# A change to a kernel

A Trainium2 kernel in Tile for eight cores. Each change is traced through the code before it is run; then its result is given, and at the end why.

## The inputs

From the reference program:

~~~python
kernel_name = 'mk_seq_postln_d2_jaxref_r4_33772b'
~~~

The reference program's inputs, by name, type and shape, before any split over the cores:

~~~text
L0_attn_x: bfloat16 [4, 1024, 256]
L0_attn_W_in: bfloat16 [1024, 256]
L0_attn_conv_w: bfloat16 [512, 1, 4]
L0_attn_conv_b: bfloat16 [512]
L0_attn_W_x: bfloat16 [96, 512]
L0_attn_W_dt: bfloat16 [512, 64]
L0_attn_b_dt: bfloat16 [512]
L0_attn_A_log: bfloat16 [512, 16]
L0_attn_W_out: bfloat16 [256, 512]
L0_ffn_w1: bfloat16 [1024, 256]
L0_ffn_b1: bfloat16 [1024]
L0_ffn_w2: bfloat16 [256, 1024]
L0_ffn_b2: bfloat16 [256]
L1_attn_Wq: bfloat16 [256, 256]
L1_attn_Wk: bfloat16 [256, 256]
L1_attn_Wv: bfloat16 [256, 256]
L1_attn_Wo: bfloat16 [256, 256]
L1_attn_bo: bfloat16 [256]
L1_ffn_router_W: bfloat16 [256, 15]
L1_ffn_router_b: bfloat16 [15]
L1_ffn_sW1: bfloat16 [256, 256]
L1_ffn_sb1: bfloat16 [256]
L1_ffn_sW2: bfloat16 [256, 256]
L1_ffn_sb2: bfloat16 [256]
L1_ffn_eW1: bfloat16 [15, 256, 256]
L1_ffn_eb1: bfloat16 [15, 256]
L1_ffn_eW2: bfloat16 [15, 256, 256]
L1_ffn_eb2: bfloat16 [15, 256]
~~~

## The kernel

This version passes the check below.

~~~python
import numpy as np
import ml_dtypes
import concourse.bass as bass
import concourse.tile as tile
from concourse import mybir
from concourse.libnrt import PhysicalAddress, get_dma_mask_from_physical, logical_to_physical_core_id
f32 = mybir.dt.float32
bf = mybir.dt.bfloat16
A = mybir.ActivationFunctionType
ALU = mybir.AluOpType
AX = mybir.AxisListType
f16 = mybir.dt.float16
NEG = -1.0e30
EPS = 1e-5
DVE_C = ()
SAFE = 75.0
FILL = 1900
FILL_T = 1400
TW = 2560
def input_shard_spec():
    return {
        "L0_attn_x": (("core_a", "core_b"), None, None),
        "L0_attn_W_dt": ("hbm", None),
        "L0_attn_b_dt": ("hbm",),
        "L0_attn_A_log": ("hbm", None),
    }
def _tables():
    a = np.arange(128)[:, None]
    b = np.arange(128)[None, :]
    t = np.zeros((2, 128, 20, 128), np.float32)
    for p in range(2):
        tri = np.where(a <= b, 0.0, NEG)
        band = np.where((a <= b) & (a >= b - 64), 0.0, NEG)
        prev = np.where(a >= b + 64, 0.0, NEG)
        for v in range(2):
            t[p, :, v] = tri
            t[p, :, 2 + v] = 0.0 if p == 1 else NEG
            t[p, :, 4 + v] = band
            t[p, :, 6 + v] = prev
            t[p, :, 8 + v] = band
            t[p, :, 10 + v] = prev if p == 1 else NEG
        t[p, :, 12] = tri.T
        t[p, :, 13] = band.T
        t[p, :, 14] = 0.0 if p == 1 else NEG
        t[p, :, 15] = prev.T
        t[p, :, 16] = prev.T if p == 1 else NEG
        t[p, :, 17] = 1.0
        h = np.arange(128) // 16
        t[p, :, 18, 0] = np.where(h % 2 == 0, 0.25, 0.0)
        t[p, :, 18, 1] = np.where(h % 2 == 1, 0.25, 0.0)
        for i in range(8):
            t[p, :, 18, 8 + i] = h == i
    oh = np.zeros((128, 16, 128), np.float32)
    for e in range(16):
        oh[e, e, :] = 1.0
    bft = ml_dtypes.bfloat16
    return np.eye(128, dtype=np.float32).astype(bft), t.astype(bft), oh.astype(bft)
def kernel(tc, ins, outs):
    nc = tc.nc
    idn, tabs, onehot = _tables()
    id_d = nc.inline_tensor(idn, "idn")
    tab_d = nc.inline_tensor(tabs, "tabs")
    oh_d = nc.inline_tensor(onehot, "onehot")
    out = outs[0]
    x_in = ins["L0_attn_x"]
    bc_d = nc.dram_tensor("bc_scratch", [32, 1024], f16)
    from contextlib import ExitStack
    with ExitStack() as st:
        st.enter_context(nc.allow_low_precision("16-bit operands, fp32 accumulation"))
        cst = st.enter_context(tc.sbuf_pool(name="cst", bufs=1))
        wk = st.enter_context(tc.sbuf_pool(name="wk", bufs=2))
        nat = st.enter_context(tc.sbuf_pool(name="nat", bufs=1))
        pp = st.enter_context(tc.psum_pool(name="pp", bufs=1))
        mam = st.enter_context(tc.sbuf_pool(name="mam", bufs=1))
        fst = ExitStack()
        fr = fst.enter_context(tc.sbuf_pool(name="fr", bufs=1))
        PB = {"mm": 3, "yacc": 1, "acc": 2, "S": 2}
        def ptile(tag, shape=(128, 512), dt=f32):
            return pp.tile(list(shape), dt, name=tag, tag=tag, bufs=PB[tag])
        def act_copy(o, i):
            nc.scalar.activation(o, i, A.Copy)
        def dve_copy(o, i):
            nc.vector.tensor_copy(o, i)
        ET = mybir.EngineType
        cols = [0.0]
        def mm_(o_, lhsT, rhs, **kw):
            n_ = 1
            for d_ in rhs.shape[1:]:
                n_ *= d_
            cols[0] += n_ * rhs.shape[0] / 128.0
            nc.tensor.matmul(o_, lhsT=lhsT, rhs=rhs, **kw)
        zt = cst.tile([128, 512], bf, name="zt")
        nc.vector.memset(zt[:], 0.0)
        def filler(o_, n, start):
            for i in range(n):
                mm_(o_, lhsT=zt[:, 0:128], rhs=zt[:], start=start, stop=start)
        def fill_to(o_, target, start=False):
            while cols[0] < target:
                filler(o_, 1, start)
            cols[0] = 0.0
        st.enter_context(tc.manual_schedule(engines={ET.PE, ET.Activation, ET.DVE, ET.Pool, ET.SP}))
        identt = cst.tile([128, 128], bf, name="identt")
        ident = identt[:]
        identh = cst.tile([128, 128], f16, name="identh")
        win = fr.tile([128, 6, 256], bf, name="win")
        W_in = ins["L0_attn_W_in"]
        xn = fr.tile([128, 8, 256], bf, name="xn")
        cw = cst.tile([128, 4, 4], bf, name="cw")
        cb = cst.tile([128, 4], bf, name="cb")
        wx = fr.tile([96, 512], bf, name="wx")
        alog = cst.tile([128, 2, 16], bf, name="alog")
        wdt = fr.tile([128, 2, 64], bf, name="wdt")
        bdt = cst.tile([128, 2], bf, name="bdt")
        wout = nat.tile([128, 2, 512], bf, name="wout")
        xown = cst.tile([128, 4, 256], bf, name="xown")
        tab = cst.tile([128, 20, 128], bf, name="tab")
        w1n = nat.tile([128, 8, 256], bf, name="w1n")
        w2n = nat.tile([128, 2, 1024], bf, name="w2n")
        qkvo_n = nat.tile([128, 4, 2, 256], bf, name="qkvo_n")
        rows = cst.tile([128, 1024 + 256 * 4 + 16], bf, name="rows")
        eb1 = cst.tile([128, 256], bf, name="eb1")
        rw = cst.tile([128, 2, 15], bf, name="rw")
        oh = cst.tile([128, 16, 128], bf, name="oh")
        eb2 = cst.tile([128, 256], bf, name="eb2")
        ew = {}
        def x_load(eng, a, n):
            eng.dma_start(out=xn[:, a:a + n, :], in_=x_in[0, a * 128:(a + n) * 128, :].rearrange("(b p) h -> p b h", p=128))
        nc.scalar.dma_start(out=ident, in_=id_d[:, :])
        nc.sync.dma_start(out=win[:, 0:4, :], in_=W_in[0:512, :].rearrange("(t p) h -> p t h", p=128))
        x_load(nc.scalar, 0, 2)
        nc.sync.dma_start(out=cw[:], in_=ins["L0_attn_conv_w"].rearrange("(t p) o k -> p t (o k)", p=128))
        nc.scalar.dma_start(out=cb[:], in_=ins["L0_attn_conv_b"].rearrange("(t p) -> p t", p=128))
        nc.sync.dma_start(out=wx[:], in_=ins["L0_attn_W_x"][:, :])
        nc.scalar.dma_start(out=alog[:], in_=ins["L0_attn_A_log"].rearrange("(t p) n -> p t n", p=128))
        nc.sync.dma_start(out=wdt[:], in_=ins["L0_attn_W_dt"].rearrange("(t p) r -> p t r", p=128))
        nc.scalar.dma_start(out=bdt[:], in_=ins["L0_attn_b_dt"].rearrange("(t p) -> p t", p=128))
        x_load(nc.sync, 2, 6)
        nc.sync.dma_start(out=w1n[:], in_=ins["L0_ffn_w1"].rearrange("(t p) d -> p t d", p=128))
        nc.sync.dma_start(out=w2n[:], in_=ins["L0_ffn_w2"].rearrange("(t p) d -> p t d", p=128))
        par_s = nc.sync.partition_id() % 2
        par_v = nc.vector.partition_id() % 2
        nc.sync.dma_start(out=win[:, 4:6, :], in_=W_in[bass.ds(par_s * 256 + 512, 256), :].rearrange("(t p) h -> p t h", p=128))
        woi = ins["L0_attn_W_out"].rearrange("(t p) d -> p t d", p=128)
        ro = {}
        def loads_a():
            for s_, off in ((0, par_s * 256), (1, (1 - par_s) * 256)):
                nc.sync.dma_start(out=wout[:, :, s_ * 256:(s_ + 1) * 256], in_=woi[:, :, bass.ds(off, 256)])
            for i, nm in enumerate(("Wq", "Wk", "Wv", "Wo")):
                nc.sync.dma_start(out=qkvo_n[:, i], in_=ins["L1_attn_" + nm].rearrange("(t p) d -> p t d", p=128))
            nc.sync.dma_start(out=xown[:], in_=x_in[0, :, :].rearrange("(j two p) h -> two p j h", p=128, two=2)[bass.ds(par_s, 1), :, :, :].rearrange("o p j h -> p (o j) h"))
            nc.sync.dma_start(out=tab[:], in_=tab_d[bass.ds(par_s, 1), :, :, :].rearrange("o p a b -> p (o a) b"))
            pos = 0
            for nm, src, n in (("b1", ins["L0_ffn_b1"], 1024), ("b2", ins["L0_ffn_b2"], 256), ("bo", ins["L1_attn_bo"], 256),
                               ("sb2", ins["L1_ffn_sb2"], 256), ("rb", ins["L1_ffn_router_b"], 15)):
                nc.sync.dma_start(out=rows[0:1, pos:pos + n], in_=src.rearrange("(o n) -> o n", o=1))
                ro[nm] = rows[:, pos:pos + n]
                pos += n if n != 15 else 16
        def loads_b():
            nc.sync.dma_start(out=rw[:], in_=ins["L1_ffn_router_W"].rearrange("(t p) e -> p t e", p=128))
            nc.sync.dma_start(out=oh[:], in_=oh_d[:, :, :])
            nc.sync.dma_start(out=eb1[0:15, :], in_=ins["L1_ffn_eb1"][:, :])
            nc.sync.dma_start(out=eb1[15:16, :], in_=ins["L1_ffn_sb1"].rearrange("(o n) -> o n", o=1))
            nc.sync.dma_start(out=eb2[0:15, :], in_=ins["L1_ffn_eb2"][:, :])
        def loads_c():
            fst.close()
            late = st.enter_context(tc.sbuf_pool(name="late", bufs=1, reuse_waits="tile"))
            ew[1] = late.tile([128, 16, 2, 256], bf, name="ew1")
            ew[2] = late.tile([128, 16, 2, 256], bf, name="ew2")
            qzs.append(late.tile([128, 4, 2, 2, 128], f16, name="qz1"))
            nc.gpsimd.memset(qzs[1][:], 0.0)
            for dst, a_, b_ in ((ew[1], "eW1", "sW1"), (ew[2], "eW2", "sW2")):
                nc.sync.dma_start(out=dst[:, 0:15].rearrange("p e t h -> p (e t) h"), in_=ins["L1_ffn_" + a_].rearrange("e (t p) h -> p (e t) h", p=128))
                nc.sync.dma_start(out=dst[:, 15], in_=ins["L1_ffn_" + b_].rearrange("(t p) h -> p t h", p=128))
        ones_row = tab[:, 17, :]
        def transpose_to(dst, srcs, width=128, eng=dve_copy, parts=128, tag="mm"):
            dt = srcs[0].dtype
            ps = ptile(tag, (128, len(srcs), 128), dt)
            idt = ident if dt == bf else identh[:]
            for i, s in enumerate(srcs):
                w = s.shape[0]
                nc.tensor.transpose(ps[0:s.shape[1], i, 0:w], s, idt[0:w, 0:w])
            def fin(e=None):
                (e or eng)(dst, ps[0:parts, :, 0:width])
            if eng is None:
                return fin
            fin()
        half = cst.tile([128, 1], f32, name="half")
        xT = fr.tile([128, 2, 8, 128], bf, name="xT")
        winT = fr.tile([128, 2, 6, 128], bf, name="winT")
        wxT = fr.tile([128, 4, 96], bf, name="wxT")
        wdtT = fr.tile([64, 2, 128], bf, name="wdtT")
        cdiag = fr.tile([128, 4, 4, 128], bf, name="cdiag")
        cwf = cst.tile([128, 4, 4], f32, name="cwf")
        cbf = cst.tile([128, 4], f32, name="cbf")
        bdtf = cst.tile([128, 2], f32, name="bdtf")
        Aneg = cst.tile([128, 2, 16], f32, name="Aneg")
        xs = fr.tile([128, 4, 1028], f16, name="xs")
        xc = fr.tile([128, 4, 1024], f16, name="xc")
        res = cst.tile([128, 2, 1024], f16, name="res")
        xd = fr.tile([96, 1024], f16, name="xd")
        delta = cst.tile([128, 2, 1024], f32, name="delta")
        du = cst.tile([128, 2, 1024], f16, name="du")
        xTf = xT[:].rearrange("p k b l -> p k (b l)")
        def xs_mm(t, a, n, eng):
            ps = ptile("mm", (128, n))
            for k in range(2):
                mm_(ps[:], lhsT=winT[:, k, t, :], rhs=xTf[:, k, a:a + n], start=k == 0, stop=k == 1)
            eng(xs[:, t, 3 + a:3 + a + n], ps[:])
        def conv_mm(t, a, n, tag="mm"):
            ps = ptile(tag, (128, n))
            for k in range(4):
                mm_(ps[:], lhsT=cdiag[:, t, k, :], rhs=xs[:, t, a + k:a + k + n], start=k == 0, stop=k == 3)
            nc.scalar.activation(xc[:, t, a:a + n], ps[:], A.Silu, bias=cbf[:, t:t + 1])
        def xdbl_mm(a, n):
            ps = ptile("acc", (128, n))
            for t in range(4):
                mm_(ps[0:96, :], lhsT=wxT[:, t, :], rhs=xc[:, t, a:a + n], start=t == 0, stop=t == 3)
            nc.vector.tensor_copy(xd[:, a:a + n], ps[0:96, :])
            nc.sync.dma_start(out=bc_d[:, a:a + n], in_=xd[64:96, a:a + n])
        def delta_mm(t, a, n):
            ps = ptile("mm", (128, n))
            mm_(ps[:], lhsT=wdtT[:, t, :], rhs=xd[0:64, a:a + n], start=True, stop=True)
            nc.scalar.activation(delta[:, t, a:a + n], ps[:], A.Softplus, bias=bdtf[:, t:t + 1])
        def du_mul(t, a, n):
            nc.vector.tensor_tensor(du[:, t, a:a + n], delta[:, t, a:a + n], xc[:, bass.ds(par_v * 2 + t, 1), a:a + n].rearrange("p o l -> p (o l)"), ALU.mult)
        def res_mm(t, a, n):
            ps = ptile("mm", (128, n))
            for k in range(2):
                mm_(ps[:], lhsT=winT[:, k, 4 + t, :], rhs=xTf[:, k, a:a + n], start=k == 0, stop=k == 1)
            nc.scalar.activation(res[:, t, a:a + n], ps[:], A.Silu)
        fp = ptile("yacc")
        filler(fp[:], 9, True)
        nc.gpsimd.memset(half[:], -0.5)
        nc.gpsimd.memset(rows[:], 0.0)
        nc.gpsimd.memset(eb1[:], 0.0)
        nc.gpsimd.memset(eb2[:], 0.0)
        for t in range(4):
            nc.gpsimd.memset(xs[:, t, 0:3], 0.0)
        nc.scalar.activation(Aneg[:], alog[:], A.Exp)
        al = cst.tile([128, 10], f32, name="al")
        w1s = w1n[:].rearrange("p t d -> p (t d)").bitcast(f16).rearrange("p (t d) -> p t d", t=8)
        w2s = w2n[:].rearrange("p t d -> p (t d)").bitcast(f16).rearrange("p (t d) -> p t d", t=2)
        warm = cst.tile([128, 1], f32, name="warm")
        nc.scalar.activation(warm[:], half[:], A.Silu)
        nc.gpsimd.tensor_copy(cwf[:], cw[:])
        nc.gpsimd.tensor_copy(cbf[:], cb[:])
        nc.gpsimd.tensor_copy(bdtf[:], bdt[:])
        nc.gpsimd.tensor_scalar(Aneg[:], Aneg[:], -1.0, None, ALU.mult)
        transpose_to(winT[:, 0, 0:4], [win[:, t, 0:128] for t in range(4)], eng=act_copy)
        transpose_to(winT[:, 1, 0:4], [win[:, t, 128:256] for t in range(4)], eng=act_copy)
        transpose_to(xT[:, :, 0:2, :], [xn[:, b, k * 128:(k + 1) * 128] for k in range(2) for b in range(2)], eng=None)(
            lambda o, i: nc.vector.tensor_copy(o, i.rearrange("p (k b) l -> p k b l", k=2)))
        for t in range(4):
            for k in range(4):
                nc.vector.tensor_scalar(cdiag[:, t, k, :], ident, cwf[:, t, k:k + 1], None, ALU.mult)
            xs_mm(t, 0, 256, act_copy if t % 2 else dve_copy)
        filler(fp[:], 2, True)
        for t in range(4):
            conv_mm(t, 0, 256, tag="mm")
        transpose_to(wxT[:], [wx[:, t * 128:(t + 1) * 128] for t in range(4)], width=96, tag="S")
        transpose_to(wdtT[:], [wdt[:, t, :] for t in range(2)], parts=64, tag="S")
        nc.vector.tensor_copy(identh[:], ident)
        filler(fp[:], 3, True)
        nc.vector.tensor_reduce(al[:, 0:8], w1n[:], AX.X, ALU.add, apply_absolute_value=True)
        nc.vector.tensor_scalar(al[:, 0:8], al[:, 0:8], 1.0 / 256, None, ALU.mult)
        xdbl_mm(0, 256)
        nc.vector.tensor_reduce(al[:, 8:10], w2n[:], AX.X, ALU.add, apply_absolute_value=True)
        nc.vector.tensor_scalar(al[:, 8:10], al[:, 8:10], 1.0 / 1024, None, ALU.mult)
        filler(fp[:], 3, True)
        for t in range(2):
            delta_mm(t, 0, 256)
        filler(fp[:], 5, True)
        for t in range(2):
            du_mul(t, 0, 256)
        KVW = 256 + 272 + 2
        ysend = cst.tile([128, 4, 256], bf, name="ysend")
        yrecv = cst.tile([128, 4, 256], bf, name="yrecv")
        ykeep = cst.tile([128, 4, 256], bf, name="ykeep")
        kvown = cst.tile([128, 4, KVW], f16, name="kvown")
        kvrecv = cst.tile([128, 5, KVW], f16, name="kvrecv")
        osend = cst.tile([128, 4, 256], bf, name="osend")
        okown = cst.tile([128, 2], f32, name="okown")
        okall = cst.tile([128, 8, 2], f32, name="okall")
        oall = nc.dram_tensor("oall", [4, 8, 128, 256], bf)
        oall2 = nc.dram_tensor("oall2", [4, 8, 128, 256], bf)
        nc.gpsimd.memset(kvrecv[:, 0, :], 0.0)
        coll = st.enter_context(tc.collective(replica_groups=[list(range(8))], shared_outs=[yrecv[:], kvrecv[:, 1:5], okall[:], oall[:, :, :, :], oall2[:, :, :, :]], sems=17))
        sems = list(coll.sems)
        def pair_send(dst, src, sem):
            for arm in tc.SwitchCoreId([mybir.EngineType.Pool], n=128):
                r = arm.logical % 8
                phys = logical_to_physical_core_id(arm.logical - r + (r ^ 1), arm.node_id_4, trn_type="TRN2")
                pa = PhysicalAddress.from_phys(phys)
                coll.remote_dma(dst, src, remote_sem=sem, dma_engine_mask=get_dma_mask_from_physical(arm.pa.phys, phys), pid=pa.pnc, routing_id=pa.rid)
            coll.wait_inc(sem, 16, acquire=[dst], expected_ns=2500)
        hst = cst.tile([128, 2, 16], f32, name="hst")
        free = dict(PB)
        def acq(tag):
            while free[tag] == 0:
                yield
            free[tag] -= 1
        def rel(tag):
            free[tag] += 1
        def ln_a(src):
            stt = wk.tile([128, 6], f32, name="ln_st", tag="ln_st", bufs=4)
            mv = wk.tile([128, 2], f32, name="ln_mv", tag="ln_mv", bufs=4)
            rs = wk.tile([128, 1], f32, name="ln_rs", tag="ln_rs", bufs=4)
            nc.vector.bn_stats(stt[:], src)
            nc.vector.bn_aggr(mv[:], stt[:])
            nc.vector.tensor_scalar(rs[:], mv[:, 1:2], EPS, None, ALU.add)
            nc.gpsimd.tensor_tensor(rs[:], rs[:], half[:], ALU.pow)
            return mv, rs
        def ln_b(dst, src, mr):
            nc.vector.tensor_scalar(dst, src, mr[0][:, 0:1], mr[1][:], ALU.subtract, ALU.mult)
        def to_T(dst, src):
            return transpose_to(dst, [src[:, k * 128:(k + 1) * 128] for k in range(2)], eng=None)
        LC = 256
        NS = 64
        bcg, yacc, dpt, dat, hct = {}, {}, {}, {}, {}
        def mamba_load(c):
            c0 = c * LC
            for g in range(4):
                b_ = mam.tile([128, 4, LC], f16, name="brep", tag="brep", bufs=5)
                c_ = mam.tile([128, 4, LC], f16, name="crep", tag="crep", bufs=5)
                nc.sync.dma_start(out=b_[:], in_=bc_d[4 * g:4 * g + 4, c0:c0 + LC].unsqueeze(0).broadcast_to((128, 4, LC)))
                nc.sync.dma_start(out=c_[:], in_=bc_d[16 + 4 * g:20 + 4 * g, c0:c0 + LC].unsqueeze(0).broadcast_to((128, 4, LC)))
                bcg[c, g] = (b_, c_)
        def m_dbu(p):
            c, pr = divmod(p, 8)
            brep = bcg[c, pr // 2][0]
            dbt = wk.tile([128, 2, 2, LC], f16, name="dbt", tag="dbt", bufs=3)
            n0 = (pr % 2) * 2
            (nc.gpsimd if pr % 4 == 3 else nc.vector).tensor_tensor(
                dbt[:], du[:, :, c * LC:(c + 1) * LC].unsqueeze(1).broadcast_to((128, 2, 2, LC)),
                brep[:, n0:n0 + 2, :].unsqueeze(2).broadcast_to((128, 2, 2, LC)), ALU.mult)
            dpt[p] = dbt
        def m_exp(s):
            c, n = divmod(s, 16)
            da = wk.tile([128, 2, LC], f16, name="da", tag="da", bufs=16)
            for t in range(2):
                nc.scalar.activation(da[:, t], delta[:, t, c * LC:(c + 1) * LC], A.Exp, scale=Aneg[:, t, n:n + 1])
            dat[s] = da
        def m_main(s):
            c, n = divmod(s, 16)
            h = wk.tile([128, 2, LC], bf, name="h", tag="h", bufs=3)
            da, dps = dat.pop(s), dpt[s // 2][:, s % 2]
            for t in range(2):
                init = 0.0 if c == 0 else hst[:, t, n:n + 1]
                nc.vector.tensor_tensor_scan(h[:, t], da[:, t], dps[:, t], init, ALU.mult, ALU.add)
            if c < 3:
                nc.gpsimd.tensor_copy(hst[:, :, n], h[:, :, LC - 1])
            hc = wk.tile([128, 2, LC], bf, name="hc", tag="hc", bufs=4)
            nc.gpsimd.tensor_tensor(hc[:], h[:], bcg[c, n // 4][1][:, n % 4].unsqueeze(1).broadcast_to((128, 2, LC)), ALU.mult)
            hct[s] = hc
        def m_y(s):
            c, n = divmod(s, 16)
            if n == 0:
                yacc[c] = ptile("yacc", (128, 2, LC))
            mm_(yacc[c][:].rearrange("p t l -> p (t l)"), lhsT=ident, rhs=hct.pop(s)[:].rearrange("p t l -> p (t l)"), start=n == 0, stop=n == 15)
        def m_out(c):
            yv = yacc[c][:].rearrange("p t (two l) -> p t two l", two=2)
            rv = res[:, :, c * LC:(c + 1) * LC].rearrange("p t (two l) -> p t two l", two=2)
            for dst, sel in ((ysend, 1 - par_v), (ykeep, par_v)):
                nc.vector.tensor_tensor(dst[:, c, :].rearrange("p (t l) -> p t l", t=2), yv[:, :, bass.ds(sel, 1)].rearrange("p t o l -> p t (o l)"),
                                        rv[:, :, bass.ds(sel, 1)].rearrange("p t o l -> p t (o l)"), ALU.mult)
        woutT = cst.tile([128, 4, 256], bf, name="woutT")
        w1T = cst.tile([128, 2, 8, 128], f16, name="w1T")
        w2T = cst.tile([128, 8, 256], f16, name="w2T")
        qkvoT = cst.tile([128, 4, 2, 256], bf, name="qkvoT")
        qmask = cst.tile([128, 2], f32, name="qmask")
        expctl = {"hold": False}
        def gen_pro():
            transpose_to(xT[:, 0, 2:8, :], [xn[:, b, 0:128] for b in range(2, 8)])
            transpose_to(xT[:, 1, 2:8, :], [xn[:, b, 128:256] for b in range(2, 8)], eng=act_copy)
            yield
            for t in range(4):
                xs_mm(t, 256, 384, act_copy)
            yield
            for t in range(4):
                xs_mm(t, 640, 384, act_copy if t % 2 else dve_copy)
            for k in range(2):
                transpose_to(winT[:, k, 4:6], [win[:, 4 + t, k * 128:(k + 1) * 128] for t in range(2)])
            yield
            for t in range(4):
                conv_mm(t, 256, 384)
            yield
            for t in range(4):
                conv_mm(t, 640, 384)
            yield
            xdbl_mm(256, 384)
            for c in range(2):
                for t in range(2):
                    res_mm(t, c * 512, 512)
            yield
            xdbl_mm(640, 384)
            mamba_load(1)
            for a_ in (256, 640):
                for t in range(2):
                    delta_mm(t, a_, 384)
            yield
            for t in range(2):
                du_mul(t, 256, 384)
            yield
            for t in range(2):
                du_mul(t, 640, 384)
            mark["pro"] = True
        mark = {}
        def gen_weights():
            for i in range(6):
                yield
            while "pro" not in mark:
                yield
            for g in range(2):
                nc.scalar.activation(w1n[:, 4 * g:4 * g + 4], w1n[:, 4 * g:4 * g + 4], A.Sign)
                yield
            for t in range(8):
                nc.vector.tensor_scalar(w1s[:, t], w1n[:, t], al[:, t:t + 1], None, ALU.mult)
            for o in range(2):
                transpose_to(woutT[:, :, o * 128:(o + 1) * 128], [wout[:, o, t * 128:(t + 1) * 128] for t in range(4)], eng=act_copy)
            yield
            for k in range(2):
                for g in range(2):
                    transpose_to(w1T[:, k, 4 * g:4 * g + 4], [w1s[:, 4 * g + t, k * 128:(k + 1) * 128] for t in range(4)], eng=act_copy if g else dve_copy)
                yield
            for g in range(2):
                nc.scalar.activation(w2n[:, g], w2n[:, g], A.Sign)
                yield
            for t in range(2):
                nc.vector.tensor_scalar(w2s[:, t], w2n[:, t], al[:, 8 + t:9 + t], None, ALU.mult)
            mark["w1"] = True
            yield
            for o in range(2):
                for g in range(2):
                    transpose_to(w2T[:, 4 * g:4 * g + 4, o * 128:(o + 1) * 128], [w2s[:, o, (4 * g + t) * 128:(4 * g + t + 1) * 128] for t in range(4)], eng=act_copy if g else dve_copy)
                yield
            nc.vector.tensor_copy(qmask[:], tab[:, 18, 0:2])
            for n_, i in enumerate((1, 2, 0, 3)):
                for f in range(2):
                    transpose_to(qkvoT[:, i, :, f * 128:(f + 1) * 128], [qkvo_n[:, i, f, k * 128:(k + 1) * 128] for k in range(2)], eng=act_copy if f else dve_copy)
                yield
            mark["weights"] = True
        x2b, qm = {}, {}
        cTs = [cst.tile([128, 128], bf, name=f"cT{i}") for i in range(2)]
        qzs = [cst.tile([128, 4, 2, 2, 128], f16, name="qz0")]
        for i in range(2):
            nc.gpsimd.memset(cTs[i][:], 0.0)
        nc.gpsimd.memset(qzs[0][:], 0.0)
        qabs = cst.tile([8, 2, 4], f32, name="qabs")
        nc.gpsimd.memset(kvown[:, :, 528:530], 0.0)
        def gen_front(j):
            while "w1" not in mark:
                yield
            yield from acq("acc")
            o = ptile("acc", (128, 256))
            mm_(o[:], lhsT=ident, rhs=xown[:, j, :], start=True, stop=False)
            for t in range(2):
                mm_(o[:], lhsT=ykeep[:, j, t * 128:(t + 1) * 128], rhs=woutT[:, t, :], start=False, stop=False)
            for t in range(2):
                mm_(o[:], lhsT=yrecv[:, j, t * 128:(t + 1) * 128], rhs=woutT[:, 2 + t, :], start=False, stop=t == 1)
            mr = ln_a(o[:])
            yield
            x1 = wk.tile([128, 256], f16, name="x1", tag="x1")
            ln_b(x1[:], o[:], mr)
            rel("acc")
            x1T = wk.tile([128, 2, 128], f16, name="x1T", tag="x1T")
            yield
            yield from acq("mm")
            to_T(x1T[:], x1)(act_copy)
            rel("mm")
            yield
            yield from acq("mm")
            yield from acq("mm")
            hT = wk.tile([128, 8, 128], f16, name="hT", tag="hT")
            pss = []
            for g in range(2):
                ps = ptile("mm", (128, 4, 128))
                for m in range(4):
                    mm = 4 * g + m
                    mm_(ps[:, m, :], lhsT=ro["b1"][:, mm * 128:(mm + 1) * 128], rhs=ones_row, start=m == 0, stop=False)
                for m in range(4):
                    mm = 4 * g + m
                    for k in range(2):
                        mm_(ps[:, m, :], lhsT=w1T[:, k, mm, :], rhs=x1T[:, k, :], start=False, stop=m == 3 and k == 1)
                pss.append(ps)
            for g in range(2):
                nc.scalar.activation(hT[:, 4 * g:4 * g + 4, :], pss[g][:], A.Gelu)
            rel("mm")
            rel("mm")
            yield from acq("acc")
            o = ptile("acc", (128, 256))
            mm_(o[:], lhsT=ident, rhs=x1[:], start=True, stop=False)
            mm_(o[:], lhsT=ones_row, rhs=ro["b2"], start=False, stop=False)
            yield
            while "weights" not in mark:
                yield
            for k in range(8):
                mm_(o[:], lhsT=hT[:, k, :], rhs=w2T[:, k, :], start=False, stop=k == 7)
            mr = ln_a(o[:])
            yield
            x2 = cst.tile([128, 256], f16, name=f"x2_{j}")
            ln_b(x2[:], o[:], mr)
            rel("acc")
            x2b[j] = x2
            x2T = wk.tile([128, 2, 128], f16, name="x2T", tag="x2T")
            yield
            yield from acq("mm")
            to_T(x2T[:], x2)(act_copy)
            rel("mm")
            yield
            kv = kvown[:, j, :]
            va = kv[:, 256:528].rearrange("p (h d) -> p h d", d=17)
            nc.gpsimd.tensor_copy(va[:, :, 16], tab[:, 17, 0:16])
            sq = wk.tile([128, 2, 2, 128], bf, name="sq", tag="sq")
            yield from acq("mm")
            ps = ptile("mm", (128, 2, 128))
            for f in range(2):
                for k in range(2):
                    mm_(ps[:, f, :], lhsT=qkvoT[:, 1, k, f * 128:(f + 1) * 128], rhs=x2T[:, k, :], start=(f == 0 and k == 0), stop=(f == 1 and k == 1))
            act_copy(kv[:, 0:256], ps[:].rearrange("p f q -> p (f q)"))
            nc.scalar.activation(sq[:, 0], ps[:], A.Square)
            rel("mm")
            yield from acq("mm")
            ps = ptile("mm", (128, 256))
            for k in range(2):
                mm_(ps[:], lhsT=x2T[:, k, :], rhs=qkvoT[:, 2, k, :], start=k == 0, stop=k == 1)
            act_copy(va[:, :, 0:16], ps[:].rearrange("p (h d) -> p h d", d=16))
            rel("mm")
            yield from acq("mm")
            ps = ptile("mm", (128, 2, 128))
            for f in range(2):
                for k in range(2):
                    mm_(ps[:, f, :], lhsT=qkvoT[:, 0, k, f * 128:(f + 1) * 128], rhs=x2T[:, k, :], start=(f == 0 and k == 0), stop=(f == 1 and k == 1))
            nc.scalar.activation(sq[:, 1], ps[:], A.Square)
            q = cst.tile([128, 2, 2, 128], f16, name=f"q_{j}")
            for v in range(2):
                nc.vector.tensor_scalar(q[:, v], ps[:], qmask[:, v:v + 1], None, ALU.mult)
            rel("mm")
            yield
            yield from acq("mm")
            ps = ptile("mm", (8, 2, 2, 128))
            mm_(ps[:].rearrange("p a f q -> p (a f q)"), lhsT=tab[:, 18, 8:16], rhs=sq[:].rearrange("p a f q -> p (a f q)"), start=True, stop=True)
            nc.vector.tensor_reduce(kv[0:8, 528:530], ps[:, 0], AX.X, ALU.max)
            nc.vector.tensor_reduce(qabs[:, :, j], ps[:, 1], AX.X, ALU.max)
            rel("mm")
            qm[j] = q
            for rg in range(4):
                nc.sync.dma_start(out=qzs[j % 2][rg * 32:rg * 32 + 32, rg], in_=q[rg * 32:rg * 32 + 32])
            send_kv(j)
            mark["kv", j] = True
        def gen_attn(j, at):
            while ("kv", j) not in mark:
                yield
            yield
            while j > 0 and ("attn", j - 1) not in mark:
                yield
            kprev = wk.tile([128, 264], f16, name="kprev", tag="kprev")
            nc.vector.tensor_copy(kprev[:, 0:128], kvrecv[:, bass.ds(par_v + j, 1), 128:256].rearrange("p o f -> p (o f)"))
            nc.vector.tensor_copy(kprev[:, 128:264], kvrecv[:, bass.ds(par_v + j, 1), 392:528].rearrange("p o f -> p (o f)"))
            yield from acq("acc")
            ov = ptile("acc", (128, 16, 17))
            work = []
            for rg in range(4):
                for i in range(j + 1):
                    work.append((rg, 0, i, 0 if i == j else None))
            for rg in range(4):
                work.append((rg, 1, j, 8 if j == 0 else 4))
            nw = len(work)
            pts = {}
            def pv(w):
                rg, f, vs, pT = pts.pop(w)
                for v in range(2):
                    hh = rg * 2 + v
                    for c in range(2):
                        mm_(ov[:, f * 8 + hh, :], lhsT=pT[:, c, v, :], rhs=vs[c][:, hh * 17:(hh + 1) * 17],
                                         start=w == 0 and v == 0 and c == 0, stop=w == nw - 1 and v == 1 and c == 1)
            for w, (rg, f, i, m) in enumerate(work):
                r0 = rg * 32
                rhs = qzs[j % 2][:, rg, :, f, :]
                if f == 0:
                    ks = [kvown[:, i, 0:128], kvrecv[:, i + 1, 0:128]]
                    vs = [kvown[:, i, 256:392], kvrecv[:, i + 1, 256:392]]
                else:
                    ks = [kvown[:, j, 128:256], kprev[:, 0:128]]
                    vs = [kvown[:, j, 392:528], kprev[:, 128:264]]
                tag = "S"
                s = ptile(tag, (128, 2, 256))
                if m is not None:
                    mm_(s[:].rearrange("p a b -> p (a b)"), lhsT=ident, rhs=tab[:, m:m + 4, :].rearrange("p a b -> p (a b)"), start=True, stop=False)
                for c in range(2):
                    mm_(s[:, c, :].rearrange("p (v q) -> p v q", v=2), lhsT=ks[c], rhs=rhs, start=m is None and c == 0, stop=c == 1)
                if w > 1:
                    pv(w - 2)
                pT = wk.tile([128, 2, 2, 128], bf, name="pT", tag="pT", bufs=4)
                nc.scalar.activation(pT[:].rearrange("p c v q -> p (c v q)"), s[:].rearrange("p a b -> p (a b)"), A.Exp)
                pts[w] = (rg, f, vs, pT)
                if w % 2 and j < 3:
                    yield
            pv(nw - 2)
            pv(nw - 1)
            rc = wk.tile([128, 16], f32, name="rc16", tag="rc16")
            nc.vector.reciprocal(rc[:], ov[:, :, 16])
            nc.vector.tensor_tensor(at[:].rearrange("p (h d) -> p h d", d=16), ov[:, :, 0:16], rc[:].unsqueeze(2).broadcast_to((128, 16, 16)), ALU.mult)
            rel("acc")
            mark["attn", j] = True
        def attn_slow(j, at):
            for h in range(16):
                f, hh = h // 8, h % 8
                rg, v = hh // 2, hh % 2
                r0 = rg * 32
                ql = qm[j][r0:r0 + 32, v, f, :]
                ks = []
                if h < 8:
                    for i in range(j + 1):
                        ks.append((kvown[:, i, :], 12 if i == j else None))
                    for i in range(j + 1):
                        ks.append((kvrecv[:, i + 1, :], 14 if i == j else None))
                else:
                    kp = wk.tile([128, KVW], f16, name="kprevs", tag="kprevs", bufs=1)
                    nc.vector.tensor_copy(kp[:], kvrecv[:, bass.ds(par_v + j, 1), :].rearrange("p o f -> p (o f)"))
                    ks = [(kvown[:, j, :], 13), (kp[:], 16 if j == 0 else 15)]
                nk = len(ks)
                ss = []
                mx = wk.tile([128, 2], f32, name="mx", tag="mx")
                for a in range(0, nk, 4):
                    s = ptile("S", (128, 4, 128))
                    part = ks[a:a + 4]
                    for i, (buf, m) in enumerate(part):
                        last = i == len(part) - 1
                        mm_(s[:, i, :], lhsT=ql, rhs=buf[r0:r0 + 32, f * 128:(f + 1) * 128], start=i == 0, stop=last and m is None, tile_position=(r0, 0))
                        if m is not None:
                            mm_(s[:, i, :], lhsT=ident, rhs=tab[:, m, :], start=False, stop=last)
                    nc.vector.tensor_reduce(mx[:, a // 4:a // 4 + 1], s[:, 0:len(part), :], AX.XY, ALU.max, negate=True)
                    ss.append((s, len(part)))
                if len(ss) == 2:
                    nc.vector.tensor_tensor(mx[:, 0:1], mx[:, 0:1], mx[:, 1:2], ALU.min)
                ov = ptile("acc", (128, 17))
                for a, (s, w) in enumerate(ss):
                    pr = wk.tile([128, 4, 128], bf, name="pr", tag="pr", bufs=1)
                    nc.scalar.activation(pr[:, 0:w, :], s[:, 0:w, :], A.Exp, bias=mx[:, 0:1])
                    pT = wk.tile([128, 2, 2, 128], bf, name="pT", tag="pT", bufs=4)
                    pTv = pT[:].rearrange("p c v q -> p (c v) q")
                    transpose_to(pTv[:, 0:w, :], [pr[:, i, :] for i in range(w)])
                    for i in range(w):
                        mm_(ov[:], lhsT=pTv[:, i, :], rhs=ks[4 * a + i][0][:, 256 + h * 17:256 + (h + 1) * 17], start=a == 0 and i == 0, stop=4 * a + i == nk - 1)
                rc = wk.tile([128, 1], f32, name="rc", tag="rc")
                nc.vector.reciprocal(rc[:], ov[:, 16:17])
                nc.vector.tensor_scalar(at[:, h * 16:(h + 1) * 16], ov[:, 0:16], rc[:], None, ALU.mult)
        def gen_moe(j, at, dst, sem, tail=False):
            aT = wk.tile([128, 2, 128], f16, name="aT", tag="aT")
            yield
            yield from acq("mm")
            to_T(aT[:], at)(act_copy)
            rel("mm")
            yield
            yield from acq("acc")
            o = ptile("acc", (128, 256))
            mm_(o[:], lhsT=ident, rhs=x2b[j][:], start=True, stop=False)
            mm_(o[:], lhsT=ones_row, rhs=ro["bo"], start=False, stop=False)
            for k in range(2):
                mm_(o[:], lhsT=aT[:, k, :], rhs=qkvoT[:, 3, k, :], start=False, stop=k == 1)
            mr = ln_a(o[:])
            yield
            x3 = wk.tile([128, 256], f16, name="x3", tag="x3")
            ln_b(x3[:], o[:], mr)
            rel("acc")
            x3T = wk.tile([128, 2, 128], f16, name="x3T", tag="x3T")
            yield
            yield from acq("mm")
            to_T(x3T[:], x3)(act_copy)
            rel("mm")
            yield
            yield from acq("mm")
            lg = ptile("mm", (128, 15))
            mm_(lg[:], lhsT=ones_row, rhs=ro["rb"], start=True, stop=False)
            for k in range(2):
                mm_(lg[:], lhsT=x3T[:, k, :], rhs=rw[:, k, :], start=False, stop=k == 1)
            m8 = wk.tile([128, 8], f32, name="m8", tag="m8")
            nc.vector.max(m8[:], lg[:])
            nm = wk.tile([128, 2], f32, name="nm", tag="nm")
            nc.vector.tensor_scalar(nm[:, 0:1], m8[:, 0:1], -1.0, None, ALU.mult)
            ex = wk.tile([128, 15], f32, name="ex", tag="ex")
            yield
            nc.scalar.activation(ex[:], lg[:], A.Exp, bias=nm[:, 0:1], accum_out=nm[:, 1:2])
            nc.vector.reciprocal(nm[:, 1:2], nm[:, 1:2])
            keep = wk.tile([128, 15], f32, name="keep", tag="keep")
            nc.vector.tensor_scalar(keep[:], lg[:], m8[:, 2:3], nm[:, 1:2], ALU.is_ge, ALU.mult)
            rel("mm")
            cwt = wk.tile([128, 16], bf, name="cwt", tag="cwt")
            nc.vector.tensor_tensor(cwt[:, 0:15], keep[:], ex[:], ALU.mult)
            nc.gpsimd.tensor_copy(cwt[:, 15:16], tab[:, 17, 0:1])
            cT = cTs[j % 2]
            yield
            yield from acq("mm")
            ps = ptile("mm", (16, 128), bf)
            nc.tensor.transpose(ps[:], cwt[:], ident)
            nc.vector.tensor_copy(cT[0:16, :], ps[:])
            rel("mm")
            yield
            crp = wk.tile([128, 16, 128], bf, name="crp", tag="crp", bufs=1)
            for g in range(4):
                yield from acq("mm")
                ps = ptile("mm", (128, 4, 128))
                for e in range(4):
                    mm_(ps[:, e, :], lhsT=oh[:, 4 * g + e, :], rhs=cT[:], start=e == 0, stop=e == 3)
                (dve_copy if tail and g % 2 else act_copy)(crp[:, 4 * g:4 * g + 4, :], ps[:])
                rel("mm")
                if g % 2 and not tail:
                    yield
            yield from acq("acc")
            o = ptile("acc", (128, 256))
            mm_(o[:], lhsT=ident, rhs=x3[:], start=True, stop=False)
            mm_(o[:], lhsT=ones_row, rhs=ro["sb2"], start=False, stop=False)
            mm_(o[:], lhsT=cT[:], rhs=eb2[:], start=False, stop=False)
            hms = {}
            def second(e):
                hm = hms.pop(e)
                for a in range(2):
                    for k in range(2):
                        mm_(o[:], lhsT=hm[:, a, k, :], rhs=ew[2][:, e + a, k, :], start=False, stop=(e == 14 and a == 1 and k == 1))
            for e in range(0, 16, 2):
                tag = "S"
                ps = ptile(tag, (128, 2, 2, 128))
                for m in range(2):
                    mm_(ps[:, :, m, :], lhsT=eb1[:, m * 128:(m + 1) * 128], rhs=oh[:, e:e + 2, :], start=m == 0, stop=False)
                    for a in range(2):
                        for k in range(2):
                            mm_(ps[:, a, m, :], lhsT=ew[1][:, e + a, k, m * 128:(m + 1) * 128], rhs=x3T[:, k, :], start=False, stop=(m == 1 and a == 1 and k == 1))
                if e > 2:
                    second(e - 4)
                hm = wk.tile([128, 2, 2, 128], bf, name="hm", tag="hm", bufs=3)
                hms[e] = hm
                cb_ = crp[:, e:e + 2, :].unsqueeze(2).broadcast_to((128, 2, 2, 128))
                if tail:
                    nc.scalar.activation(hm[:], ps[:], A.Relu)
                    nc.vector.tensor_tensor(hm[:], hm[:], cb_, ALU.mult)
                elif e % 6 == 4:
                    nc.scalar.activation(hm[:], ps[:], A.Relu)
                    nc.vector.tensor_tensor(hm[:], hm[:], cb_, ALU.mult)
                    yield
                else:
                    nc.scalar.activation(hm[:], ps[:], A.Relu)
                    nc.gpsimd.tensor_tensor(hm[:], hm[:], cb_, ALU.mult)
                    yield
            second(12)
            if not tail:
                yield
            second(14)
            mr = ln_a(o[:])
            yield
            ln_b(osend[:, j, :], o[:], mr)
            rel("acc")
            inc = coll.remote_dma_broadcast_einops(dst[j], osend[:, j, :], remote_sem=sem, repeat="R p f -> S R p f")
            coll.wait_inc(sem, inc, acquire=[dst[j]])
            nc.sync.dma_start(out=out[:, :, :].rearrange("b (j r) h -> j b r h", r=256)[j], in_=dst[j].rearrange("(b two) p h -> b (two p) h", two=2))
        def guard():
            qx = wk.tile([8, 2], f32, name="qx", tag="qx")
            km = wk.tile([8, 2], f32, name="km", tag="km")
            k2 = wk.tile([8, 2], f32, name="k2", tag="k2")
            okb = wk.tile([8, 2], bf, name="okb", tag="okb")
            nc.vector.tensor_reduce(qx[:], qabs[:], AX.X, ALU.max)
            nc.vector.tensor_reduce(km[:], kvown[0:8, :, 528:530].rearrange("p j f -> p f j"), AX.X, ALU.max)
            nc.vector.tensor_reduce(k2[:], kvrecv[0:8, 1:5, 528:530].rearrange("p j f -> p f j"), AX.X, ALU.max)
            nc.vector.tensor_tensor(km[:], km[:], k2[:], ALU.max)
            nc.vector.tensor_tensor(qx[:], qx[:], km[:], ALU.mult)
            nc.vector.tensor_scalar(okb[:], qx[:], 16.0 * SAFE * SAFE, None, ALU.is_le)
            ps = ptile("mm", (128, 2))
            mm_(ps[:], lhsT=tab[0:8, 17, :], rhs=okb[:], start=True, stop=True)
            nc.vector.tensor_reduce(okown[:, 0:1], ps[:], AX.X, ALU.add)
            nc.vector.tensor_copy(okown[:, 1:2], okown[:, 0:1])
            inc = coll.remote_dma_broadcast_einops(okall[:], okown[:], remote_sem=sems[16], repeat="R p f -> S p R f")
            coll.wait_inc(sems[16], inc, acquire=[okall[:]])
        def guard_flag():
            tot = cst.tile([128, 1], f32, name="tot")
            nc.vector.tensor_reduce(tot[:], okall[:, :, 0], AX.X, ALU.add)
            flag = cst.tile([128, 1], mybir.dt.int32, name="flag")
            nc.vector.tensor_scalar(flag[:], tot[:], 127.5, None, ALU.is_ge)
            return flag
        def send_y(c):
            pair_send(yrecv[:, c:c + 1, :], ysend[:, c:c + 1, :], sems[c])
        def send_kv(c):
            pair_send(kvrecv[:, 1 + c:2 + c, :], kvown[:, c:c + 1, :], sems[4 + c])
        ats = {}
        def gen_post(c):
            m_out(c)
            send_y(c)
            yield
            yield
            yield from gen_front(c)
            if c == 3:
                guard()
            ats[c] = wk.tile([128, 256], f16, name="at", tag="at")
            yield from gen_attn(c, ats[c])
            while c > 0 and ("moe", c - 1) not in mark:
                yield
            yield from gen_moe(c, ats[c], oall, sems[8 + c], tail=bool(mark.get("tail")))
            mark["moe", c] = True
        mamba_load(0)
        loads_a()
        loads_b()
        active = [gen_pro(), gen_weights()]
        def advance():
            for g in list(active):
                try:
                    next(g)
                except StopIteration:
                    active.remove(g)
        ptr = {"exp": 0}
        def exps(upto):
            while ptr["exp"] <= min(upto, NS - 1) and (ptr["exp"] < 16 or "pro" in mark or not expctl["hold"]):
                m_exp(ptr["exp"])
                ptr["exp"] += 1
        m_dbu(0)
        exps(15)
        for s_ in range(NS):
            c, n = divmod(s_, 16)
            if s_ >= 2:
                m_y(s_ - 2)
            if s_ % 16 == 1 and s_ > 2:
                active.append(gen_post(c - 1))
            if s_ % 16 == 6 and 1 <= c <= 2:
                mamba_load(c + 1)
            if not expctl["hold"]:
                exps(s_ + 3 if c > 0 else 15)
            else:
                exps(s_)
            if s_ % 2 == 0 and s_ + 2 < NS and (s_ // 2 + 1) % 4 == 3:
                m_dbu(s_ // 2 + 1)
            m_main(s_)
            if s_ % 2 == 0 and s_ + 2 < NS and (s_ // 2 + 1) % 4 != 3:
                m_dbu(s_ // 2 + 1)
            advance()
            if s_ >= 2 and (s_ - 2) % 16 != 15:
                fill_to(yacc[(s_ - 2) // 16][:].rearrange("p t l -> p (t l)"), FILL)
            if "pro" in mark and not ew:
                loads_c()
        m_y(NS - 2)
        m_y(NS - 1)
        mark["tail"] = True
        active.append(gen_post(3))
        ft = ptile("yacc")
        while active:
            active.reverse()
            advance()
            active.reverse()
            fill_to(ft[:], FILL_T, True)
        def run(g):
            for _ in g:
                pass
        flag = guard_flag()
        rv = nc.values_load(flag[0:1, 0:1], min_val=0, max_val=1)
        with tc.If(rv == 0):
            for j in range(4):
                at2 = wk.tile([128, 256], f16, name="at", tag="at")
                attn_slow(j, at2)
                run(gen_moe(j, at2, oall2, sems[12 + j], tail=True))
~~~

## The check

Each version is built for the chip and then run in the instruction-level simulator with its race detector on. The run must end, and the outputs must be finite and agree with the reference within bounds. A version can fail by a data race, a semaphore race, a deadlock, NaN or inf, wrong values, a read of memory that it has not written, or a refusal by the build. The simulator fills memory that was never written with NaN and refuses most reads of bytes that still belong to an earlier tile. Tile gives a tile its slot at its first write; tiles of one tag take their slots in the order in which the code first writes them, while other ready work may be reordered; a deadlock over slots is found when the kernel is built.

## Change 1, to the kernel above

~~~diff
--- before.py
+++ after.py
@@ -168,7 +168,19 @@
             ew[2] = late.tile([128, 16, 2, 256], bf, name="ew2")
             qzs.append(late.tile([128, 4, 2, 2, 128], f16, name="qz1"))
             nc.gpsimd.memset(qzs[1][:], 0.0)
-            for dst, a_, b_ in ((ew[1], "eW1", "sW1"), (ew[2], "eW2", "sW2")):
+            def piece(dst, a_, b_, g):
+                nc.gpsimd.memset(dst[:, 4 * g, 0, 0:1], 0.0)
+                if g < 3:
+                    nc.sync.dma_start(out=dst[:, 4 * g:4 * g + 4].rearrange("p e t h -> p (e t) h"), in_=ins["L1_ffn_" + a_][4 * g:4 * g + 4].rearrange("e (t p) h -> p (e t) h", p=128))
+                else:
+                    nc.sync.dma_start(out=dst[:, 12:15].rearrange("p e t h -> p (e t) h"), in_=ins["L1_ffn_" + a_][12:15].rearrange("e (t p) h -> p (e t) h", p=128))
+                    nc.sync.dma_start(out=dst[:, 15], in_=ins["L1_ffn_" + b_].rearrange("(t p) h -> p t h", p=128))
+            for g in range(4):
+                pend.append(lambda g=g: piece(ew[1], "eW1", "sW1", g))
+                pend.append(lambda g=g: piece(ew[2], "eW2", "sW2", g))
+        pend = []
+        def unused():
+            for dst, a_, b_ in ():
                 nc.sync.dma_start(out=dst[:, 0:15].rearrange("p e t h -> p (e t) h"), in_=ins["L1_ffn_" + a_].rearrange("e (t p) h -> p (e t) h", p=128))
                 nc.sync.dma_start(out=dst[:, 15], in_=ins["L1_ffn_" + b_].rearrange("(t p) h -> p t h", p=128))
         ones_row = tab[:, 17, :]
@@ -317,14 +329,14 @@
         LC = 256
         NS = 64
         bcg, yacc, dpt, dat, hct = {}, {}, {}, {}, {}
-        def mamba_load(c):
+        def load_group(G):
+            c, g = divmod(G, 4)
             c0 = c * LC
-            for g in range(4):
-                b_ = mam.tile([128, 4, LC], f16, name="brep", tag="brep", bufs=5)
-                c_ = mam.tile([128, 4, LC], f16, name="crep", tag="crep", bufs=5)
-                nc.sync.dma_start(out=b_[:], in_=bc_d[4 * g:4 * g + 4, c0:c0 + LC].unsqueeze(0).broadcast_to((128, 4, LC)))
-                nc.sync.dma_start(out=c_[:], in_=bc_d[16 + 4 * g:20 + 4 * g, c0:c0 + LC].unsqueeze(0).broadcast_to((128, 4, LC)))
-                bcg[c, g] = (b_, c_)
+            b_ = mam.tile([128, 4, LC], f16, name="brep", tag="brep", bufs=5)
+            c_ = mam.tile([128, 4, LC], f16, name="crep", tag="crep", bufs=5)
+            nc.sync.dma_start(out=b_[:], in_=bc_d[4 * g:4 * g + 4, c0:c0 + LC].unsqueeze(0).broadcast_to((128, 4, LC)))
+            nc.sync.dma_start(out=c_[:], in_=bc_d[16 + 4 * g:20 + 4 * g, c0:c0 + LC].unsqueeze(0).broadcast_to((128, 4, LC)))
+            bcg[c, g] = (b_, c_)
         def m_dbu(p):
             c, pr = divmod(p, 8)
             brep = bcg[c, pr // 2][0]
@@ -340,13 +352,18 @@
             for t in range(2):
                 nc.scalar.activation(da[:, t], delta[:, t, c * LC:(c + 1) * LC], A.Exp, scale=Aneg[:, t, n:n + 1])
             dat[s] = da
-        def m_main(s):
+        hcur = {}
+        def m_scan(s, t):
             c, n = divmod(s, 16)
-            h = wk.tile([128, 2, LC], bf, name="h", tag="h", bufs=3)
-            da, dps = dat.pop(s), dpt[s // 2][:, s % 2]
-            for t in range(2):
-                init = 0.0 if c == 0 else hst[:, t, n:n + 1]
-                nc.vector.tensor_tensor_scan(h[:, t], da[:, t], dps[:, t], init, ALU.mult, ALU.add)
+            if t == 0:
+                hcur[s] = wk.tile([128, 2, LC], bf, name="h", tag="h", bufs=3)
+            h = hcur[s]
+            init = 0.0 if c == 0 else hst[:, t, n:n + 1]
+            nc.vector.tensor_tensor_scan(h[:, t], dat[s][:, t], dpt[s // 2][:, s % 2, t], init, ALU.mult, ALU.add)
+        def m_hc(s):
+            c, n = divmod(s, 16)
+            h = hcur.pop(s)
+            dat.pop(s)
             if c < 3:
                 nc.gpsimd.tensor_copy(hst[:, :, n], h[:, :, LC - 1])
             hc = wk.tile([128, 2, LC], bf, name="hc", tag="hc", bufs=4)
@@ -381,6 +398,8 @@
             for k in range(2):
                 transpose_to(winT[:, k, 4:6], [win[:, 4 + t, k * 128:(k + 1) * 128] for t in range(2)])
             yield
+            for i in range(4):
+                yield
             for t in range(4):
                 conv_mm(t, 256, 384)
             yield
@@ -393,7 +412,7 @@
                     res_mm(t, c * 512, 512)
             yield
             xdbl_mm(640, 384)
-            mamba_load(1)
+            mark["bc"] = True
             for a_ in (256, 640):
                 for t in range(2):
                     delta_mm(t, a_, 384)
@@ -593,7 +612,7 @@
                 pT = wk.tile([128, 2, 2, 128], bf, name="pT", tag="pT", bufs=4)
                 nc.scalar.activation(pT[:].rearrange("p c v q -> p (c v q)"), s[:].rearrange("p a b -> p (a b)"), A.Exp)
                 pts[w] = (rg, f, vs, pT)
-                if w % 2 and j < 3:
+                if j < 3:
                     yield
             pv(nw - 2)
             pv(nw - 1)
@@ -733,7 +752,7 @@
                 if tail:
                     nc.scalar.activation(hm[:], ps[:], A.Relu)
                     nc.vector.tensor_tensor(hm[:], hm[:], cb_, ALU.mult)
-                elif e % 6 == 4:
+                elif e % 6 != 4:
                     nc.scalar.activation(hm[:], ps[:], A.Relu)
                     nc.vector.tensor_tensor(hm[:], hm[:], cb_, ALU.mult)
                     yield
@@ -794,7 +813,9 @@
                 yield
             yield from gen_moe(c, ats[c], oall, sems[8 + c], tail=bool(mark.get("tail")))
             mark["moe", c] = True
-        mamba_load(0)
+        for G in range(4):
+            load_group(G)
+        ptr_g = [4]
         loads_a()
         loads_b()
         active = [gen_pro(), gen_weights()]
@@ -810,29 +831,39 @@
                 m_exp(ptr["exp"])
                 ptr["exp"] += 1
         m_dbu(0)
-        exps(15)
+        E0 = [4, 6, 8, 10, 12, 14, 15]
+        exps(3)
         for s_ in range(NS):
             c, n = divmod(s_, 16)
             if s_ >= 2:
                 m_y(s_ - 2)
             if s_ % 16 == 1 and s_ > 2:
                 active.append(gen_post(c - 1))
-            if s_ % 16 == 6 and 1 <= c <= 2:
-                mamba_load(c + 1)
-            if not expctl["hold"]:
-                exps(s_ + 3 if c > 0 else 15)
+            while "bc" in mark and ptr_g[0] < 16 and 4 * ptr_g[0] - 15 <= s_:
+                load_group(ptr_g[0])
+                ptr_g[0] += 1
+            if s_ < 16:
+                exps(E0[min(s_, 6)])
+                if "pro" in mark:
+                    exps(s_ + 4)
             else:
-                exps(s_)
+                exps(s_ + 4)
             if s_ % 2 == 0 and s_ + 2 < NS and (s_ // 2 + 1) % 4 == 3:
                 m_dbu(s_ // 2 + 1)
-            m_main(s_)
+            m_scan(s_, 0)
+            if s_ >= 16:
+                advance()
+            m_scan(s_, 1)
+            m_hc(s_)
             if s_ % 2 == 0 and s_ + 2 < NS and (s_ // 2 + 1) % 4 != 3:
                 m_dbu(s_ // 2 + 1)
             advance()
             if s_ >= 2 and (s_ - 2) % 16 != 15:
-                fill_to(yacc[(s_ - 2) // 16][:].rearrange("p t l -> p (t l)"), FILL)
+                fill_to(yacc[(s_ - 2) // 16][:].rearrange("p t l -> p (t l)"), FILL if s_ > 12 else 0)
             if "pro" in mark and not ew:
                 loads_c()
+            if ew and pend and s_ % 2 == 0:
+                pend.pop(0)()
         m_y(NS - 2)
         m_y(NS - 1)
         mark["tail"] = True
~~~

### Trace

1. Hunks in order.
 - `loads_c`: the four expert-weight DMAs become eight `piece` calls queued in `pend`, each starting with a one-element Pool memset. Touches `ew[1]`, `ew[2]` in pool `late`.
 - `unused`: never called, loops over `()`.
 - `mamba_load(c)` becomes `load_group(G)`: tags `brep`/`crep`, 5 slots each.
 - `m_main` splits into `m_scan(s, t)` and `m_hc(s)`: tag `h` (3), `da` (16), `hst`, `hc` (4).
 - `gen_pro`: four more yields; `mamba_load(1)` becomes `mark["bc"]`.
 - `gen_attn`: yields after every work item when `j < 3`; `S`, `pT` (4), `acc`.
 - `gen_moe`: `e % 6 != 4` swaps Pool and DVE for the product into `hm`.
 - Main loop: staged exps, paced group loads, a second `advance()` from s=16, filler 0 up to s=12, one `pend` pop per even s.

2. Trip times of `gen_pro`, with one `advance()` per trip below 16. Transposes at s=0, `xs_mm` at 1 and 2, empty yields at 3 to 6, `conv_mm` at 7 and 8, `xdbl_mm(256, 384)` and `res_mm` at 9, `xdbl_mm(640, 384)` with `mark["bc"]` and `delta_mm` at 10, `du_mul` at 11 and 12, where `pro` is set. Everything below is measured against these.

3. Are groups loaded before use, and is `bc_d` written first? `bc` is seen at s=11, after both `xdbl_mm` writes of `bc_d` in program order. Then `4*G-15 <= 11` admits G=4, 5, 6; G=7 goes at s=13, G=8 at 17, G=15 at 45. The first reader of group 4 is `m_dbu(8)`, emitted at s=14 (s//2+1 = 8). In general a group is first read at s=4G-2 and loaded no later than max(11, 4G-15). `du` for columns 256 to 639 is written at s=11, before that `m_dbu`. Closed.

4. Could a load wait for a slot whose reader comes later on a queue? G takes the slot of G-5, whose last reader is `m_hc(4(G-5)+3)`, trip 4G-17. The load comes at 4G-15 or later. At s=11, G5 reuses G0 (last at s=3) and G6 reuses G1 (last at s=7); at 13 G7 reuses G2 (last at 11). Every wait points backwards in program order, so SP cannot lock up here.

5. Exponentials. `exps(3)` runs first, then limits 4, 6, 8, 10, 12, 14, 15 at s=0..6; `m_scan(s, 0)` always finds `dat[s]`. Only after `pro`, at s=13, does `exps(17)` read delta columns 256 on, written at s=10. In the sixteen `da` slots, exp 16 takes slot 0, read by scans at s=0. From s=16 the lead is 4. No early read.

6. The scan split. `dpt[s // 2][:, s % 2, t]` names the same [128, 256] block as `[:, s % 2]` then `[:, t]`. `h` is created at t=0 and popped in `m_hc` after both scans. `hst[:, :, n]` is written by Pool in `m_hc(s)` and read by the scan of s+16, a tracked dependency. The inserted `advance()` does not touch `h`, `da` or `dbt`. Operands unchanged, so legality is unchanged.

7. yacc, one slot. `m_y(15)` runs at s=17, `gen_post(0)` is appended the same trip, and its first advance (between the scans) runs `m_out(0)`; `m_y(16)` allocates the next tile at s=18. The filler is skipped at s=17 by `(s_ - 2) % 16 != 15`. Target 0 adds no filler and still resets `cols`. The same holds at 33 and 49.

8. Are bytes of the closed `fr` pool still in use when `late` is written? `loads_c` runs at the end of s=12, after `gen_pro`'s last `du_mul` (reader of `xc`); `gen_weights` uses `nat` and `cst` only. The first write of `ew[1]` is now `nc.gpsimd.memset(dst[:, 4 * g, 0, 0:1], 0.0)` on Pool, which takes the slot and its waits. Is the DMA ordered behind those waits? Piece g's DMA covers element (4g, 0, 0), so it has a write-after-write dependency on that memset. In piece 3, `dst[:, 15]` does not overlap the memset, but SP issues it after `dst[:, 12:15]`, whose wait SP has already passed; and earlier pieces have carried the tile past its reuse wait. The Trainium skill says semaphore waits for a DMA happen on the issuing sequencer before dispatch, which is what makes that argument hold. Index ranges: 0:4, 4:8, 8:12, 12:15 and 15 cover all sixteen experts. Pool writing SBUF is legal.

9. Are all pieces written before `gen_moe(0)` reads them? Pops at s=12, 14, ..., 26; the last is `ew[2]` piece 3 at 26. `gen_weights`: signs at 12, 13, then two steps per trip from 16; `w1` set in the second advance of 17, `weights` in the first of 21. `gen_post(0)`, advance 1 at s=17: advance 3 starts the front, 7 and 8 wait for `weights`, 9 to 13 finish the front, 14 to 21 are eight attention items, 22 enters moe. Advance 20 is the last in s=26, and the expert loop needs some eight more advances after 22. Closed with room. `qzs[1]` is appended at s=12, first needed by j=1.

10. Attention yield per item. `s` is filled and read by Exp before the yield, so no `S` tile is live across it. `pT` holds at most w, w-1, w-2, against 4 slots; attentions are serialised by `mark["attn", j - 1]`. `acc`: `ov` and the moe `o` may both be held, and a front then spins in `acq`; neither holder acquires another tag while holding, so both finish. `lg` stays in `mm` across a yield, but only one moe runs, leaving two slots for `gen_weights` or `guard`.

11. Overlap of posts. Post 1 begins 32 advances after post 0, whose total is about 41; its front ends near 45. So fronts do not overlap and the two-slot tags (`x1`, `hT`, `at`) hold. Post 2 begins at s=49; its attention takes advances 14 to 29 and its moe begins at 30, the last advance of s=63, after moe 1 ends near s=55. `at` of post 3 reuses post 1's slot, long read.

12. `hm` on DVE: bf16 SBUF product with the broadcast `crp`, the form that the `tail` branch uses; Pool now gets e=4 and 10. At most two or three `hm` live, since `second(e - 4)` precedes the next allocation. Both branches still yield. Collective semaphores keep one use each.

13. Nothing found fails. The riskiest new access is the piecewise DMA into the reused `fr` space; the one-element memset that each piece's first DMA overwrites closes it, with SP's order for `dst[:, 15]`. The second risk, the load pacing, closes with `4 * ptr_g[0] - 15 <= s_`, two trips after the slot's last reader. The forecast is a pass.

Verdict before the run: it passes the check (chance of passing: 86 in 100).

### Result

The version passed the check.

## Why change 1 passed

A near version deadlocked:

~~~text
concourse.bass_interp.DeadlockException: Deadlock detected!
Tile crep_1151 (needed by I-1153, InstDMACopy from kernel.py::338) is waiting for a slot of tag 'crep' (without tag= or offset=, a tile's tag is its name) of pool 'mam' (bufs=5); all of that tag's slots are held by crep_1139, crep_1143, crep_1147, crep_654, crep_658.
Tile hc_1431 (needed by I-1432, InstTensorTensor from kernel.py::370) is waiting for a slot of tag 'hc' (without tag= or offset=, a tile's tag is its name) of pool 'wk' (bufs=4); all of that tag's slots are held by hc_1165, hc_1340, hc_1366, hc_1401.
If the tiles on a line above must be live at the same time, raise bufs= for their tag or give some of them another tag.
[cut]
~~~

From that version to this one:

~~~diff
--- before.py
+++ after.py
@@ -330,12 +330,12 @@
         NS = 64
         bcg, yacc, dpt, dat, hct = {}, {}, {}, {}, {}
-        def mamba_load(c):
+        def load_group(G):
+            c, g = divmod(G, 4)
             c0 = c * LC
-            for g in range(4):
-                b_ = mam.tile([128, 4, LC], f16, name="brep", tag="brep", bufs=5)
-                c_ = mam.tile([128, 4, LC], f16, name="crep", tag="crep", bufs=5)
-                nc.sync.dma_start(out=b_[:], in_=bc_d[4 * g:4 * g + 4, c0:c0 + LC].unsqueeze(0).broadcast_to((128, 4, LC)))
-                nc.sync.dma_start(out=c_[:], in_=bc_d[16 + 4 * g:20 + 4 * g, c0:c0 + LC].unsqueeze(0).broadcast_to((128, 4, LC)))
-                bcg[c, g] = (b_, c_)
+            b_ = mam.tile([128, 4, LC], f16, name="brep", tag="brep", bufs=5)
+            c_ = mam.tile([128, 4, LC], f16, name="crep", tag="crep", bufs=5)
+            nc.sync.dma_start(out=b_[:], in_=bc_d[4 * g:4 * g + 4, c0:c0 + LC].unsqueeze(0).broadcast_to((128, 4, LC)))
+            nc.sync.dma_start(out=c_[:], in_=bc_d[16 + 4 * g:20 + 4 * g, c0:c0 + LC].unsqueeze(0).broadcast_to((128, 4, LC)))
+            bcg[c, g] = (b_, c_)
         def m_dbu(p):
             c, pr = divmod(p, 8)
@@ -413,5 +413,5 @@
             yield
             xdbl_mm(640, 384)
-            mamba_load(1)
+            mark["bc"] = True
             for a_ in (256, 640):
                 for t in range(2):
@@ -814,5 +814,7 @@
             yield from gen_moe(c, ats[c], oall, sems[8 + c], tail=bool(mark.get("tail")))
             mark["moe", c] = True
-        mamba_load(0)
+        for G in range(4):
+            load_group(G)
+        ptr_g = [4]
         loads_a()
         loads_b()
@@ -838,6 +840,7 @@
             if s_ % 16 == 1 and s_ > 2:
                 active.append(gen_post(c - 1))
-            if s_ % 16 == 6 and 1 <= c <= 2:
-                mamba_load(c + 1)
+            while "bc" in mark and ptr_g[0] < 16 and 4 * ptr_g[0] - 15 <= s_:
+                load_group(ptr_g[0])
+                ptr_g[0] += 1
             if s_ < 16:
                 exps(E0[min(s_, 6)])
~~~

The risk is SP queue order. In the near version, `if s_ % 16 == 6 and 1 <= c <= 2:` at s=22 puts groups 8 to 11 on SP together. Group 11 needs group 6's `crep` slot, last read by `m_hc(27)`. By count, the holders printed (crep_654, crep_658, crep_1139, crep_1143, crep_1147) are groups 6 to 10, and crep_1151 is group 11. The hc line fits s=26 waiting on the tile of s=22.

The message does not name the remaining links; likely they are these. With two advances per trip, the front's `qzs` DMAs reach SP at s=23, behind group 11. Attention's first matmul reading them is on PE the same trip, ahead of `m_y(22)` at s=24. So the hc slot waits for PE, PE for SP, SP for `m_hc(27)`, and that for the hc slot.

`4 * ptr_g[0] - 15 <= s_` issues G at least two trips after `m_hc(4G-17)`, the last reader of G-5, so no load waits on a later trip. In the starting kernel, which has the same burst, one advance per trip put that attention at s=28, after `m_y(23)`.

The rule comes from message and code: under `tc.manual_schedule`, which here lists all five engines, a slot wait holds its in-order queue.

On a chip. No chip run of this version is shown, and a pass in the simulator leaves that open.

The trace in hindsight. The forecast was right. Step 4 decided it with "last reader is `m_hc(4(G-5)+3)`, trip 4G-17" against `4 * ptr_g[0] - 15 <= s_`; it left out the PE attention matmul and the `qzs` DMAs that close the near version's cycle. Step 13 ranked the piecewise weight DMA above this pacing, though the near version broke in the pacing.

Step 9, "needs some eight more advances after 22": ten, since the expert loop starts in advance 32. Step 11, "advances 14 to 29 and its moe begins at 30, the last advance of s=63": without the weights wait the code gives 12 to 27, and moe at 28, in s=62. By the same count post 1's front ends at advance 43, not "near 45". None of these changes the result. The pass settles the doubt about the reused `fr` space in the simulator only; the doubt about the `acc` waits is settled when the kernel is built.

To carry over. When a loop is made to advance other generators more often, recheck each batched load on a shared DMA queue: its slot's last reader should come earlier in program order, or nothing that reader needs may wait behind the load.
